# A change to a kernel

A Trainium2 kernel in raw Bass. Each change is traced through the code before it is run; then its result is given, and at the end why.

## The inputs

From the reference program:

~~~python
kernel_name = 'mk_decoder_postln_d1_seqx_r4_195c32'
~~~

The reference program's inputs, by name, type and shape:

~~~text
x: float32 [4, 512, 512]
ctx_1024: float32 [4, 512, 256]
L0_attn_Wq: float32 [512, 512]
L0_attn_Wk: float32 [512, 512]
L0_attn_Wv: float32 [512, 512]
L0_attn_Wo: float32 [512, 512]
L0_attn_lambda_q1: float32 [16]
L0_attn_lambda_k1: float32 [16]
L0_attn_lambda_q2: float32 [16]
L0_attn_lambda_k2: float32 [16]
L0_attn_gamma: float32 [32]
L0_xattn_Wq: float32 [512, 512]
L0_xattn_bq: float32 [512]
L0_xattn_Wk: float32 [256, 512]
L0_xattn_bk: float32 [512]
L0_xattn_Wv: float32 [256, 512]
L0_xattn_bv: float32 [512]
L0_xattn_Wkv_dca: float32 [256, 1024]
L0_xattn_bkv_dca: float32 [1024]
L0_xattn_qn_w: float32 [32]
L0_xattn_qn_b: float32 [32]
L0_xattn_kn_w: float32 [32]
L0_xattn_kn_b: float32 [32]
L0_xattn_kn_dca_w: float32 [32]
L0_xattn_kn_dca_b: float32 [32]
L0_xattn_Wo: float32 [512, 512]
L0_xattn_bo: float32 [512]
L0_ffn_wq_gate: int32 [1408, 512]
L0_ffn_s_gate: float32 [1408]
L0_ffn_wq_up: int32 [1408, 512]
L0_ffn_s_up: float32 [1408]
L0_ffn_wq_down: int32 [512, 1408]
L0_ffn_s_down: float32 [512]
~~~

## The kernel

This version passes the check below. Parts that the changes do not touch are left out, as marked.

~~~python
from contextlib import ExitStack
import concourse.bass as bass
from concourse import mybir
F32 = mybir.dt.float32
F32R = mybir.dt.float32r
I32 = mybir.dt.int32
ALU = mybir.AluOpType
ACT = mybir.ActivationFunctionType
AX_X = mybir.AxisListType.X
ENGINES = [mybir.EngineType.SP, mybir.EngineType.DVE, mybir.EngineType.Activation,
           mybir.EngineType.Pool, mybir.EngineType.PE]
P = 128
B, S, E = 4, 512, 512
H, HW = 16, 32
HD = HW // 2
# ... lines 16 to 19 left out
TT = S // P
EC = E // P
CC = CD // P
FC = HID // P
G = P // HW
# ... lines 25 to 27 left out
BATCHES = 2
LOOP_SEMS = 180
DMA = 16
LN_AND_EXP = "natural_log_exp_and_others"
def loop_over_batch(nc, ctx, names, build, batches=1):
    sems = {n: ctx.enter_context(nc.semaphore(n, num=LOOP_SEMS + i)) for i, n in enumerate(names)}
# ... lines 34 to 37 left out
class Banks:
    def __init__(self, order, tiles, sems):
        self.at = {key: i for i, key in enumerate(order)}
        self.tiles, self.sems = tiles, sems
# ... lines 42 to 50 left out
def three_products(pe, out, weights, moving, first, last):
    (w_hi, w_lo), (m_hi, m_lo) = weights, moving
    pe.matmul(out, w_hi, m_hi, start=first, stop=False)
    pe.matmul(out, w_hi, m_lo, start=False, stop=False)
    return pe.matmul(out, w_lo, m_hi, start=False, stop=last)
def split_weights(nc, ctx, name, sources, width, integers=False, centre=()):
# ... lines 57 to 60 left out
    with ExitStack() as inner:
        raw = inner.enter_context(nc.sbuf_tensor(f"{name}_raw", [P, slots, width], I32 if integers else F32))
        mean = inner.enter_context(nc.sbuf_tensor(f"{name}_mean", [P, slots, width // HW], F32))
# ... lines 64 to 67 left out
        for n, (piece, _) in enumerate(sources):
            where[piece] = (hi[:, n * width:(n + 1) * width], lo[:, n * width:(n + 1) * width])
        with nc.Block() as block:
            @block.sync
            def _(sp):
                for n, (piece, src) in enumerate(sources):
                    if n >= slots:
                        sp.wait_ge(lo_done, n - slots + 1)
                    sp.dma_start(raw[:, n % slots, :], src).then_inc(raw_in[n % slots], DMA)
            @block.scalar
            def _(act):
                for n, (piece, _) in enumerate(sources):
                    if piece in centre:
                        act.wait_ge(centred, 2 * (1 + [p for p, _ in sources if p in centre].index(piece)))
                    act.wait_ge(raw_in[n % slots], DMA * (n // slots + 1))
                    if integers:
                        act.activation(where[piece][0], raw[:, n % slots, :], ACT.Copy,
                                       bias=-ZERO_POINT).then_inc(hi_done, 1)
                    else:
                        act.activation(where[piece][0], raw[:, n % slots, :], ACT.Copy).then_inc(hi_done, 1)
            @block.vector
            def _(dve):
                steps = 0
                for n, (piece, _) in enumerate(sources):
                    dve.wait_ge(raw_in[n % slots], DMA * (n // slots + 1))
                    full = raw[:, n % slots, :]
                    if piece in centre:
                        by_head = full.rearrange("p (h d) -> p h d", d=HW)
                        dve.tensor_reduce(mean[:, n % slots, :], by_head, AX_X, ALU.add).then_inc(centred, 1)
                        steps += 1
                        dve.wait_ge(centred, steps)
                        dve.scalar_tensor_tensor(
                            by_head, mean[:, n % slots, :].unsqueeze(2).broadcast_to([P, width // HW, HW]),
                            -1.0 / HW, by_head, ALU.mult, ALU.add).then_inc(centred, 1)
# ... lines 102 to 104 left out
                    if integers:
                        dve.scalar_tensor_tensor(where[piece][1], full, -ZERO_POINT, where[piece][0].bitcast(F32),
                                                 ALU.add, ALU.subtract).then_inc(lo_done, 1)
# ... lines 108 to 111 left out
def self_projections(nc, t, scratch):
    with ExitStack() as ctx:
        sources = [((m, k), t[m][k * P:(k + 1) * P, :]) for m in ("wq", "wk", "wv") for k in range(EC)]
        w = split_weights(nc, ctx, "w1", sources, E)
        sb = lambda n, shape, dt=F32: ctx.enter_context(nc.sbuf_tensor(n, shape, dt))
# ... lines 117 to 119 left out
        products = sb("rope_products", [P, 2, 4, S])
# ... lines 121 to 123 left out
        psum = [ctx.enter_context(nc.psum_tensor(f"ps1_{n}", [P, S], F32)) for n in range(8)]
# ... lines 125 to 127 left out
            def _(sp):
                sp.dma_start(trig[:, :, :], t["trig"]).then_inc(trig_in, DMA)
                sp.wait_ge(trig_in, DMA)
# ... lines 131 to 137 left out
        def build(block, b, sems):
            bank = Banks(order, psum, sems)
            @block.sync
            def _(sp):
                for k in range(EC):
                    sp.dma_start(x_raw[:, k, :], t["xT"][bass.ds(b, 1), k * P:(k + 1) * P, :]
                                 .rearrange("a p n -> p (a n)")).then_inc(sems[f"x_in{k}"], DMA)
                for n, (m, j) in enumerate(turns):
                    if n == 2:
                        sp.wait_ge(sems["v_done"], TT)
                        sp.dma_start(scratch["v"][bass.ds(b, 1)].rearrange("a p n -> p (a n)"),
                                     v[:, :, :].rearrange("p t n -> p (t n)")).then_inc(sems["v_out_done"], DMA)
                    sp.wait_ge(sems["lo_done"], n + 1)
                    sp.dma_start(scratch[m][bass.ds(b, 1), :, j].rearrange("a k (p e) n -> p (a k) e n", e=2),
                                 parts[:, n % 2].rearrange("p k (e n) -> p k e n", e=2)
                                 ).then_inc(sems[f"parts_out{n % 2}"], DMA)
                sp.wait_ge(sems["v_out_done"], DMA)
                sp.wait_ge(sems["parts_out0"], 2 * DMA)
                sp.wait_ge(sems["parts_out1"], 2 * DMA)
            @block.scalar
            def _(act):
                for k in range(EC):
                    act.wait_ge(sems[f"x_in{k}"], DMA)
                    act.activation(x_hi[:, k, :], x_raw[:, k, :], ACT.Copy).then_inc(sems["x_hi_done"], 1)
                def hi_part(n):
                    act.wait_ge(sems["rotated_ready"], n + 1)
                    if n >= 2:
                        act.wait_ge(sems[f"parts_out{n % 2}"], DMA * (n // 2))
                    act.activation(parts[:, n % 2, 0, :].bitcast(F32R), rotated[:, n % 2, :],
                                   ACT.Copy).then_inc(sems["hi_done"], 1)
                hi_part(0)
                hi_part(1)
                for n in range(TT):
                    act.wait_ge(bank.full(("v", n, 0)), bank.round(("v", n, 0)) + 1)
                    act.activation(v[:, n, :], bank.tile(("v", n, 0))[:, :], ACT.Copy).then_inc(sems["v_done"], 1)
                hi_part(2)
                hi_part(3)
            @block.gpsimd
            def _(pool):
                for n in range(len(turns)):
                    pool.wait_ge(sems["products_ready"], n + 1)
                    if n >= 2:
                        pool.wait_ge(sems["hi_done"], n - 1)
                    pool.tensor_tensor(rotated[:, n % 2, 0:S], products[:, n % 2, 0, :], products[:, n % 2, 1, :],
                                       ALU.subtract)
                    pool.tensor_tensor(rotated[:, n % 2, S:2 * S], products[:, n % 2, 2, :],
                                       products[:, n % 2, 3, :], ALU.add).then_inc(sems["rotated_ready"], 1)
                    pool.wait_ge(sems["hi_done"], n + 1)
                    pool.wait_ge(sems["rotated_ready"], n + 1)
                    pool.tensor_tensor(parts[:, n % 2, 1, :].bitcast(F32R), rotated[:, n % 2, :],
                                       parts[:, n % 2, 0, :], ALU.subtract).then_inc(sems["lo_done"], 1)
            @block.vector
            def _(dve):
                for k in range(EC):
                    dve.wait_ge(sems["x_hi_done"], k + 1)
                    dve.wait_ge(sems[f"x_in{k}"], DMA)
                    dve.tensor_tensor(x_lo[:, k, :], x_raw[:, k, :], x_hi[:, k, :].bitcast(F32),
                                      ALU.subtract).then_inc(sems["x_lo_done"], 1)
                for n, (m, j) in enumerate(turns):
                    even, odd = (m, j, 0), (m, j, 1)
                    if n >= 2:
                        dve.wait_ge(sems["rotated_ready"], n - 1)
                    dve.wait_ge(bank.full(even), bank.round(even) + 1)
                    dve.tensor_tensor(products[:, n % 2, 0, :], bank.tile(even)[:, :], trig[:, 0, :], ALU.mult)
                    dve.tensor_tensor(products[:, n % 2, 2, :], bank.tile(even)[:, :], trig[:, 1, :],
                                      ALU.mult)
                    dve.wait_ge(bank.full(odd), bank.round(odd) + 1)
                    dve.tensor_tensor(products[:, n % 2, 1, :], bank.tile(odd)[:, :], trig[:, 1, :],
                                      ALU.mult)
                    dve.tensor_tensor(products[:, n % 2, 3, :], bank.tile(odd)[:, :], trig[:, 0, :],
                                      ALU.mult).then_inc(sems["products_ready"], 1)
            @block.tensor
            def _(pe):
                for i, key in enumerate(order):
                    m, j, e = key
                    if bank.round(key):
                        pe.wait_ge(sems["products_ready"], i // 2 - 3)
                    for k in range(EC):
                        if i == 0:
                            pe.wait_ge(sems["x_hi_done"], k + 1)
                            pe.wait_ge(sems["x_lo_done"], k + 1)
                        xk = (x_hi[:, k, :], x_lo[:, k, :])
                        if m == "v":
                            xk = tuple(a[:, j * P:(j + 1) * P] for a in xk)
                            mm = three_products(pe, bank.tile(key)[:, :], xk, w["wv", k], k == 0, k == EC - 1)
                        else:
                            c = (2 * j + e) * P
                            wk = tuple(a[:, c:c + P] for a in w["w" + m, k])
                            mm = three_products(pe, bank.tile(key)[:, :], wk, xk, k == 0, k == EC - 1)
                    mm.then_inc(bank.full(key), 1)
        loop_over_batch(nc, ctx, names, build)
def attention(nc, t, scratch, kind):
    cross = kind == "cross"
    NHB = H // G if cross else 2 * H // G
    NH = BATCHES * NHB
    RW = HW if cross else HD
    SCALE = float(RW) ** -0.5
    BIAS = 96
    ROWS = BIAS + (4 if cross else 2)
# ... lines 237 to 248 stand in the diff
        ident = sb("ident", [P, P])
        head_mean = sb("head_mean", [P, P])
        key_rows = sb("key_rows", [P, S])
        neg_max = sb("neg_max", [P, 2, NM])
        m_hi, m_lo = sb("m_hi", [P, 2, P]), sb("m_lo", [P, 2, P])
        log_sum = sb("log_sum", [P, S])
        inv_sum = sb("inv_sum", [P, S])
        first = sb("first", [P, S])
        out = sb("out", [P, 2, S])
        lam = sb("lam", [P, 4, HD])
        lam_sums = sb("lam_sums", [P, 2])
        lam_work = sb("lam_work", [P, 3, HD])
        neg_lam = sb("neg_lam", [P, 1])
        gamma = sb("gamma", [P, 2])
        diff = sb("diff", [P, 2, S])
        mean_sq = sb("mean_sq", [P, 2, S])
        ps_s = [ctx.enter_context(nc.psum_tensor(f"{kind}_ps_s{n}", [P, S], F32)) for n in range(2)]
        ps_t = [ctx.enter_context(nc.psum_tensor(f"{kind}_ps_t{n}", [P, 2 * S], F32)) for n in range(2)]
        ps_o = ctx.enter_context(nc.psum_tensor(f"{kind}_ps_o", [P, S], F32))
        ps_l = ctx.enter_context(nc.psum_tensor(f"{kind}_ps_l", [P, S], F32))
        sem = lambda n: ctx.enter_context(nc.semaphore(f"{kind}_{n}"))
        const_in, const_set, lam_in, lam_done = sem("const_in"), sem("const_set"), sem("lam_in"), sem("lam_done")
        with nc.Block() as block:
            @block.sync
            def _(sp):
                sp.dma_start(ident[:, :], t["ident"]).then_inc(const_in, DMA)
                sp.dma_start(head_mean[:, :], t["head_mean"]).then_inc(const_in, DMA)
                sp.dma_start(key_rows[BIAS:BIAS + 4, :], t["key_rows"]).then_inc(const_in, DMA)
                if not cross:
                    for n, name in enumerate(("lambda_q1", "lambda_k1", "lambda_q2", "lambda_k2")):
                        sp.dma_start(lam[:, n, :], t[name].partition_broadcast(P)).then_inc(lam_in, DMA)
                    sp.dma_start(gamma[:, 0:1], t["gamma"]).then_inc(lam_in, DMA)
                sp.wait_ge(const_in, 3 * DMA)
            @block.vector
            def _(dve):
                dve.memset(ones[:, :], 1.0)
# ... lines 285 to 287 left out
                if cross:
                    dve.wait_ge(const_in, 3 * DMA)
                    for n in range(SLOTS):
                        for u in range(4):
                            dve.tensor_copy(k_stack[BIAS:ROWS, n, u, :], key_rows[BIAS:ROWS, :])
                else:
                    dve.memset(k_stack[BIAS:ROWS, :, :, :].bitcast(F32), 1.0)
                    dve.wait_ge(lam_in, 5 * DMA)
                    for n in range(2):
                        dve.tensor_tensor(lam_work[:, n, :], lam[:, 2 * n, :], lam[:, 2 * n + 1, :],
                                          ALU.mult).then_inc(lam_done, 1)
                    dve.wait_ge(lam_done, 2)
                    dve.tensor_reduce(lam_sums[:, :], lam_work[:, 0:2, :], AX_X, ALU.add).then_inc(lam_done, 1)
                    dve.tensor_scalar(gamma[:, 1:2], gamma[:, 0:1], 1.0 - LAMBDA_INIT, None, ALU.mult)
                    dve.wait_ge(lam_done, 4)
                    dve.scalar_tensor_tensor(neg_lam[:, :], lam_work[:, 2, 1:2], -LAMBDA_INIT, lam_work[:, 2, 0:1],
                                             ALU.add, ALU.subtract)
            @block.scalar
            def _(act):
                if not cross:
                    act.wait_ge(lam_done, 3)
# ... lines 309 to 314 stand in the diff
                u = []
# ... lines 316 to 342 stand in the diff
        NOUT = BATCHES * NOUTB
        assert BATCHES == 2
        NB = 4 if cross else 2
        def build(block, b, sems):
            stack_in = [sems[f"stack_in{n}"] for n in range(SLOTS)]
            bias_in = [sems[f"bias_in{n}"] for n in range(SLOTS)]
            out_stored = [sems[f"out_stored{n}"] for n in range(2)]
            def scratch_of(name, batch):
                rest = " ".join("defg"[:len(scratch[name].shape) - 1])
                return scratch[name].rearrange(f"(i j) {rest} -> i j {rest}", j=BATCHES)[bass.ds(b, 1), batch]
            @block.sync
            def _(sp):
                def gather(h):
                    if h >= SLOTS:
                        sp.wait_ge(sems["shifted_ready"], 2 * TT * (h - SLOTS + 1))
                    batch, hb = divmod(h, NHB)
                    for m, stack, kinds in (("q", q_stack, (0, 0, 1)), ("k", k_stack, (0, 1, 0))):
                        for term, part in enumerate(kinds):
                            if cross:
                                src = scratch_of("c" + m, batch)[:, part, hb]
                            else:
                                r0 = (hb % 4) * 4 * HD
                                src = scratch_of(m, batch)[:, part, hb // 4, r0:r0 + 4 * HD]
                            sp.dma_start(stack[term * RW:(term + 1) * RW, h % SLOTS, :, :].bitcast(F32),
                                         src.rearrange("a (c r) n -> r (a c) n", c=4)
                                         ).then_inc(stack_in[h % SLOTS], DMA)
                def bias(h):
                    sp.wait_ge(sems["scores_read"], use_at["maxima", h] + 1)
                    for n in range(NB):
                        part = (m_hi, m_lo)[n % 2]
                        sp.dma_start(
                            q_stack[BIAS + n:BIAS + n + 1, h % SLOTS, :, :].bitcast(F32)
                            .rearrange("a u (t n) -> a (u t) n", t=TT),
                            part[16 * (n // 2):16 * (n // 2) + 16, h % 2, :]).then_inc(bias_in[h % SLOTS], DMA)
                def store(g):
                    sp.wait_ge(sems["out_done"], g + 1)
                    batch, gb = divmod(g, NOUTB)
                    sp.dma_start(scratch_of("ctx" if cross else "attn", batch)[:, gb]
# ... lines 381 to 383 left out
                for batch in range(BATCHES):
                    sp.dma_start(v[:, batch, :, :].rearrange("p t n -> p (t n)"),
                                 scratch_of("cv" if cross else "v", batch).rearrange("a p n -> p (a n)")
                                 ).then_inc(sems[f"v_in{batch}"], DMA)
# ... lines 388 to 391 left out
                for h in range(NH):
                    if h + SLOTS < NH:
                        gather(h + SLOTS)
                    if h + 2 < NH:
                        bias(h + 2)
                    if not cross and h % 2 == 0 and h:
                        store(h // 2 - 1)
                    if cross and h:
# ... lines 400 to 404 left out
            def _(pe):
                def run(key):
# ... lines 407 to 410 left out
                    if key[0] == "scores":
                        _, h, u, n = key
                        if u == 0 and n == 0:
                            pe.wait_ge(stack_in[h % SLOTS], 6 * DMA * (h // SLOTS + 1))
                        pe.matmul(bank[:, :], q_stack[0:BIAS, h % SLOTS, u, n * P:(n + 1) * P],
                                  k_stack[0:BIAS, h % SLOTS, u, :], start=True, stop=True
                                  ).then_inc(sems["scores_ready"], 1)
                    elif key[0] == "maxima":
                        pe.wait_ge(sems["scores_read"], use_at["scores", key[1], 3, TT - 1] + 1)
                        pe.transpose(bank[0:NM, 0:P], neg_max[:, key[1] % 2, :], ident[:, :]
                                     ).then_inc(sems["scores_ready"], 1)
                    else:
                        pe.wait_ge(sems["squares_done"], key[1] + 1)
                        pe.matmul(bank[:, :], head_mean[:, :], mean_sq[:, 0, :], start=True, stop=True
                                  ).then_inc(sems["scores_ready"], 1)
                def shifted(st, pair):
                    h, c = divmod(st, TT)
                    if c == 0 and pair == 0:
                        pe.wait_ge(bias_in[h % SLOTS], NB * DMA * (h // SLOTS + 1))
                    e = 2 * st + pair
                    if e >= 2:
                        pe.wait_ge(sems["exp_done"], e - 1)
                    for i in range(2):
                        mm = pe.matmul(ps_t[pair][:, i * S:(i + 1) * S],
# ... lines 435 to 489 stand in the diff
            def _(act):
                def inverse(key):
# ... lines 492 to 498 stand in the diff
                        act.wait_ge(sems["output_read"], n)
                    act.activation(inv_sum[:, :], log_sum[:, :], ACT.Exp, scale=-1.0).then_inc(sems["inverse_done"], 1)
                def rms(g):
                    act.wait_ge(sems["scores_read"], use_at["rms", g] + 1)
                    act.activation(mean_sq[:, 0, :], mean_sq[:, 1, :], ACT.Ln).then_inc(sems["rms_log"], 1)
                    act.wait_ge(sems["rms_log"], g + 1)
                    act.activation(mean_sq[:, 1, :], mean_sq[:, 0, :], ACT.Exp, scale=-0.5).then_inc(sems["rms_done"], 1)
                nc.scalar.preload_act_table_set(LN_AND_EXP)
                for st in range(STEPS + 3):
                    if st < STEPS:
                        for pair in range(2):
# ... lines 510 to 517 stand in the diff
                        if key in result_at:
                            inverse(key)
                    if not cross and st % (2 * TT) == 3 and st > 3 and st < STEPS:
# ... lines 521 to 526 stand in the diff
                    i = use_at[key]
                    bank = ps_s[i % 2]
                    dve.wait_ge(sems["scores_ready"], i + 1)
                    if key[0] == "scores":
                        _, h, u, n = key
                        if u == 0 and n == 0 and h >= 2:
                            dve.wait_ge(sems["scores_ready"], use_at["maxima", h - 2] + 1)
                        col = 4 * u + n
                        if cross:
                            dve.tensor_reduce(neg_max[:, h % 2, col:col + 1], bank[:, 0:NK], AX_X, ALU.max,
                                              negate=True)
                            red = dve.tensor_reduce(neg_max[:, h % 2, 16 + col:17 + col], bank[:, NK:S], AX_X,
                                                    ALU.max, negate=True)
                        else:
                            red = dve.tensor_reduce(neg_max[:, h % 2, col:col + 1], bank[:, :], AX_X, ALU.max,
                                                    negate=True)
                        red.then_inc(sems["scores_read"], 1)
                    elif key[0] == "maxima":
                        h = key[1]
                        if h >= 2:
                            dve.wait_ge(bias_in[(h - 2) % SLOTS], NB * DMA * ((h - 2) // SLOTS + 1))
                        dve.tensor_copy(m_hi[0:NM, h % 2, :].bitcast(F32R), bank[0:NM, 0:P]
                                        ).then_inc(sems["turned_hi"], 1)
                        dve.wait_ge(sems["turned_hi"], h + 1)
                        dve.tensor_tensor(m_lo[0:NM, h % 2, :].bitcast(F32R), bank[0:NM, 0:P],
                                          m_hi[0:NM, h % 2, :], ALU.subtract).then_inc(sems["scores_read"], 1)
                    else:
                        g = key[1]
                        if g:
                            dve.wait_ge(sems["out_done"], g)
                        dve.tensor_scalar(mean_sq[:, 1, :], bank[:, :], RMS_EPS, None, ALU.add
                                          ).then_inc(sems["scores_read"], 1)
# ... lines 559 to 565 stand in the diff
                        dve.tensor_tensor(first[:, :], ps_o[:, :], inv_sum[:, :], ALU.mult
                                          ).then_inc(sems["output_read"], 1)
                        return
                    dve.tensor_tensor(diff[:, 0, :], ps_o[:, :], inv_sum[:, :], ALU.mult).then_inc(sems["output_read"], 1)
                def combine(key):
                    n = result_at[key]
                    g = n // 2
                    dve.wait_ge(sems["output_read"], n + 1)
                    if cross:
                        if g >= 2:
                            dve.wait_ge(out_stored[g % 2], DMA * (g // 2))
                        dve.tensor_tensor(out[:, g % 2, :], diff[:, 0, :], first[:, :], ALU.add
                                          ).then_inc(sems["out_done"], 1)
                        return
                    dve.scalar_tensor_tensor(diff[:, 1, :], diff[:, 0, :], neg_lam[:, 0:1], first[:, :],
                                             ALU.mult, ALU.add).then_inc(sems["diff_done"], 1)
# ... lines 582 to 594 left out
                for st in range(STEPS + 3):
                    finished = [key for key in products.get(st - 1, []) if key in result_at]
                    early_ones = list(uses[st]) if st < STEPS else []
                    for key in early_ones[:1]:
# ... lines 599 to 601 left out
                    for key in early_ones[1:]:
                        read(key)
                    for key in finished:
                        if result_at[key] % 2:
                            combine(key)
                    if not cross and st % (2 * TT) == 3 and 3 < st < STEPS:
                        finish(st // (2 * TT) - 1)
                for key in uses[STEPS]:
                    read(key)
                if not cross:
                    finish(NH // 2 - 1)
        if cross:
            last_keys = sb("last_keys", [P, 2, HW])
            masks = sb("masks", [P, 2])
            mask_in, mask_set = sem("mask_in"), sem("mask_set")
            with nc.Block() as block:
                @block.sync
                def _(sp):
                    sp.dma_start(masks[:, :], t["masks"]).then_inc(mask_in, DMA)
                @block.vector
                def _(dve):
                    dve.wait_ge(mask_in, DMA)
                    for n in range(2):
                        dve.tensor_scalar(last_keys[:, n, :], ones[:, :], masks[:, n:n + 1], None, ALU.mult)
        loop_over_batch(nc, ctx, names, build, BATCHES)
def middle(nc, t, scratch):
    with ExitStack() as ctx:
# ... lines 629 to 636 left out
        sb = lambda n, shape, dt=F32: ctx.enter_context(nc.sbuf_tensor(f"m_{n}", shape, dt))
        DEPTH = 4
# ... lines 639 to 659 left out
        psum = [ctx.enter_context(nc.psum_tensor(f"ps3_{n}", [P, S], F32)) for n in range(8)]
# ... lines 661 to 664 left out
            def _(sp):
                for tile, name in ((ident, "ident"), (head_mean, "head_mean"), (centring, "centring"),
                                   (masks, "masks")):
                    sp.dma_start(tile[:, :], t[name]).then_inc(const_in, DMA)
                sp.dma_start(bias_raw[:, :, :], t["head_bias"]).then_inc(const_in, DMA)
                sp.dma_start(affine[:, :], t["head_affine"]).then_inc(const_in, DMA)
                sp.dma_start(bv[:, 0, :], t["xbv"].partition_broadcast(P)).then_inc(const_in, DMA)
                sp.dma_start(bv[:, 1, :], t["xbkv_dca"][E:2 * E].partition_broadcast(P)).then_inc(const_in, DMA)
                sp.wait_ge(const_in, 8 * DMA)
            @block.vector
            def _(dve):
                dve.memset(eps[:, 0:1], LN_EPS)
                dve.memset(eps[:, 1:2], HEAD_EPS)
                dve.wait_ge(bias_ready, 1)
                dve.tensor_copy(bias[:, :, :].rearrange("p n k -> p (n k)"), psum[0][:, 0:3 * EC])
            @block.tensor
            def _(pe):
                pe.wait_ge(const_in, 8 * DMA)
                pe.matmul(psum[0][:, 0:3 * EC], centring[:, :], bias_raw[:, :, :].rearrange("p n k -> p (n k)"),
                          start=True, stop=True).then_inc(bias_ready, 1)
# ... lines 685 to 688 left out
        names = ["a_in", "c_in", "x_in", "a_hi", "a_lo", "c_hi", "c_lo", "z_done", "stats_done", "moments_done",
                 "log_done", "rstd_done", "x1_done", "x1_out", "y_hi_done", "y_lo_done", "centred_done",
                 "squares_done", "head_log", "scale_done", "scaled_done", "normed_done", "hi_done", "lo_done",
                 "parts_out0", "parts_out1", "v_done", "vm_done", "v_out0", "v_out1"] + Banks.names(8)
        def build(block, b, sems):
# ... lines 694 to 699 left out
            def _(sp):
# ... lines 701 to 710 left out
                for n, (m, j) in enumerate(heads):
# ... lines 712 to 723 left out
            def _(act):
# ... lines 725 to 771 left out
                act.activation(log_var[:, :], moments[:, :, 1], ACT.Ln, bias=eps[:, 0:1]).then_inc(sems["log_done"], 1)
                act.wait_ge(sems["log_done"], 1)
# ... lines 774 to 798 left out
            def _(pool):
                for n in range(len(heads)):
                    pool.wait_ge(sems["normed_done"], n + 1)
                    pool.wait_ge(sems["hi_done"], n + 1)
                    pool.tensor_tensor(parts[:, n % 2, 1, :].bitcast(F32R), normed[:, n % 2, :],
                                       parts[:, n % 2, 0, :], ALU.subtract).then_inc(sems["lo_done"], 1)
            @block.vector
            def _(dve):
# ... lines 807 to 819 left out
                for n in range(TT):
                    full(dve, ("wo", n))
                    dve.tensor_tensor(z[:, n, :], bank.tile(("wo", n))[:, :], x_in[:, n, :], ALU.add
# ... lines 823 to 832 left out
                def affine_norm(n):
# ... lines 834 to 841 left out
                    if m == "k":
                        dve.tensor_scalar(normed[:, n % 2, 0:MAIN], centred[:, n % DEPTH, 0:MAIN],
                                          affine[:, 2:3], affine[:, 3:4], ALU.mult, ALU.add)
                        dve.tensor_scalar(normed[:, n % 2, MAIN:S], centred[:, n % DEPTH, MAIN:S],
                                          affine[:, 4:5], affine[:, 5:6], ALU.mult, ALU.add
                                          ).then_inc(sems["normed_done"], 1)
                    else:
                        dve.tensor_scalar(normed[:, n % 2, :], centred[:, n % DEPTH, :],
                                          affine[:, 0:1], affine[:, 1:2], ALU.mult, ALU.add
                                          ).then_inc(sems["normed_done"], 1)
                for n in range(TT + 1):
# ... lines 853 to 857 left out
                    dve.tensor_tensor(v[:, n % 2, :], bank.tile(key)[:, :], bv[:, n // TT, :], ALU.add
# ... lines 859 to 871 left out
            def _(pe):
                for key in order:
# ... lines 874 to 889 left out
                    if m == "wo":
                        for k in range(EC):
                            pe.wait_ge(sems["a_hi"], k + 1)
                            pe.wait_ge(sems["a_lo"], k + 1)
                            rows = tuple(a[:, k, j * P:(j + 1) * P] for a in (y_hi, y_lo))
                            mm = three_products(pe, ps[:, :], rows, w["wo", k], k == 0, k == EC - 1)
                    elif m == "k":
                        pe.wait_ge(sems["c_hi"], CC)
                        pe.wait_ge(sems["c_lo"], CC)
                        for name, a, z in (("xwk", 0, MAIN), ("xwk_dca", MAIN, S)):
                            for k in range(CC):
                                wk = tuple(x[:, j * P:(j + 1) * P] for x in w[name, k])
                                ck = (c_hi[:, k, a:z], c_lo[:, k, a:z])
                                mm = three_products(pe, ps[:, a:z], wk, ck, k == 0, k == CC - 1)
                    elif m == "v":
                        tile, name = (j, "xwv") if j < TT else (TT - 1, "xwv_dca")
                        for k in range(CC):
                            ck = tuple(a[:, k, tile * P:(tile + 1) * P] for a in (c_hi, c_lo))
                            mm = three_products(pe, ps[:, :], ck, w[name, k], k == 0, k == CC - 1)
                    elif m == "turn":
                        pe.wait_ge(sems["x1_done"], TT)
                        for n in range(TT):
                            mm = pe.transpose(ps[:, n * P:(n + 1) * P], x_in[:, n, j * P:(j + 1) * P], ident[:, :])
                    elif m == "q":
                        for k in range(EC):
# ... lines 915 to 917 left out
                            mm = three_products(pe, ps[:, :], wk, (y_hi[:, k, :], y_lo[:, k, :]),
                                                k == 0, k == EC - 1)
                    else:
                        n = heads.index((m[0], j))
                        pe.wait_ge(sems["squares_done"], n + 1)
                        mm = pe.matmul(ps[:, :], head_mean[:, :], squares[:, n % DEPTH, :], start=True, stop=True)
                    mm.then_inc(bank.full(key), 1)
        loop_over_batch(nc, ctx, names, build)
def ffn(nc, t, scratch):
    with ExitStack() as ctx:
# ... lines 928 to 932 left out
        sb = lambda n, shape, dt=F32: ctx.enter_context(nc.sbuf_tensor(f"f_{n}", shape, dt))
# ... lines 934 to 944 left out
        ps_y = [ctx.enter_context(nc.psum_tensor(f"ps5_y{n}", [P, S], F32)) for n in range(TT)]
# ... lines 946 to 949 left out
            def _(sp):
                sp.dma_start(ident[:, :], t["ident"]).then_inc(const_in, DMA)
                sp.dma_start(bo[:, :], t["xbo"].partition_broadcast(P)).then_inc(const_in, DMA)
                sp.dma_start(s_down[:, :], t["sd"].partition_broadcast(P)).then_inc(const_in, DMA)
                sp.dma_start(s_up[:, :, :], t["s_up"]).then_inc(const_in, DMA)
                sp.wait_ge(const_in, 4 * DMA)
            @block.vector
            def _(dve):
                dve.memset(eps[:, :], LN_EPS)
        order = [("turn", k) for k in range(EC)] + [(m, c) for c in range(FC) for m in ("wg", "wu")]
        names = ["a_in", "x_in", "biased", "a_hi", "a_lo", "wo_full", "z_done", "stats_done", "moments_done",
                 "log_done", "rstd_done", "x2_done", "y_hi_done", "y_lo_done", "silu_done", "hidden_done",
                 "h_hi_done", "h_lo_done", "down_done", "y_full", "scaled_done", "out_done",
                 "out_stored"] + Banks.names(4)
        def build(block, b, sems):
# ... lines 965 to 968 left out
            def _(sp):
                sp.dma_start(a_raw[:, :, :], scratch["ctx"][bass.ds(b, 1)].rearrange("a k p n -> p (a k) n")
                             ).then_inc(sems["a_in"], DMA)
                sp.dma_start(x_in[:, :, :], scratch["x1"][bass.ds(b, 1)].rearrange("a (t p) e -> p (a t) e", p=P)
                             ).then_inc(sems["x_in"], DMA)
                sp.wait_ge(sems["out_done"], TT)
                sp.dma_start(t["out"][bass.ds(b, 1)].rearrange("a (t p) e -> p (a t) e", p=P), x_in[:, :, :]
                             ).then_inc(sems["out_stored"], DMA)
                sp.wait_ge(sems["out_stored"], DMA)
            @block.gpsimd
            def _(pool):
                pool.wait_ge(sems["x_in"], DMA)
                for n in range(TT):
                    pool.tensor_tensor(x_in[:, n, :], x_in[:, n, :], bo[:, :], ALU.add).then_inc(sems["biased"], 1)
            @block.scalar
            def _(act):
# ... lines 985 to 987 left out
                def inverse(turn):
                    act.wait_ge(sems["moments_done"], TT * (turn + 1))
                    act.activation(log_var[:, :], moments[:, :, 1], ACT.Ln, bias=eps[:, 0:1]
                                   ).then_inc(sems["log_done"], 1)
                    act.wait_ge(sems["log_done"], turn + 1)
# ... lines 993 to 1009 left out
            def _(dve):
# ... lines 1011 to 1028 left out
                for n in range(TT):
                    dve.wait_ge(sems["wo_full"], n + 1)
                    dve.wait_ge(sems["biased"], n + 1)
                    dve.tensor_tensor(z[:, n, :], ps_y[n][:, :], x_in[:, n, :], ALU.add).then_inc(sems["z_done"], 1)
# ... lines 1033 to 1052 left out
                for n in range(TT):
# ... lines 1054 to 1056 left out
                    dve.tensor_tensor(z[:, n, :], z[:, n, :], x_in[:, n, :], ALU.add).then_inc(sems["z_done"], 1)
# ... lines 1058 to 1060 left out
            def _(pe):
                for n in range(TT):
                    for k in range(EC):
                        pe.wait_ge(sems["a_hi"], k + 1)
                        pe.wait_ge(sems["a_lo"], k + 1)
                        rows = tuple(a[:, k, n * P:(n + 1) * P] for a in (y_hi, y_lo))
                        mm = three_products(pe, ps_y[n][:, :], rows, wo["xwo", k], k == 0, k == EC - 1)
                    mm.then_inc(sems["wo_full"], 1)
                pe.wait_ge(sems["x2_done"], TT)
                for k in range(EC):
                    ps = bank.tile(("turn", k))
                    for n in range(TT):
                        mm = pe.transpose(ps[:, n * P:(n + 1) * P], x_in[:, n, k * P:(k + 1) * P], ident[:, :])
                    mm.then_inc(bank.full(("turn", k)), 1)
                def down(c):
# ... lines 1076 to 1079 left out
                    for n in range(TT):
                        rows = (h_hi[:, c % 2, n * P:(n + 1) * P], h_lo[:, c % 2, n * P:(n + 1) * P])
                        mm = three_products(pe, ps_y[n][:, :], rows, w_down["wd", c], c == 0, c == FC - 1)
                        if c == FC - 1:
                            mm.then_inc(sems["y_full"], 1)
                    if c < FC - 1:
                        mm.then_inc(sems["down_done"], 1)
                for c in range(FC):
                    for i, m in enumerate(("wg", "wu")):
# ... lines 1089 to 1095 left out
                        for k in range(EC):
# ... lines 1097 to 1099 left out
                            mm = three_products(pe, bank.tile(key)[:, :], wk, (y_hi[:, k, :], y_lo[:, k, :]),
                                                k == 0, k == EC - 1)
                        mm.then_inc(bank.full(key), 1)
# ... lines 1103 to 1106 left out
def build(nc, t):
# ... lines 1108 to 1115 left out
    attention(nc, t, scratch, "cross")
    ffn(nc, t, scratch)
def rope_order(np):
    f = np.arange(E).reshape(2, 2, G, 2, PAIRS, 2)
    return f.transpose(0, 5, 1, 3, 2, 4).reshape(E)
def kernel(**inputs):
# ... lines 1122 to 1126 left out
    kv = np.concatenate([a["L0_xattn_Wk"], a["L0_xattn_Wv"]], -1).reshape(CD, H, 2, HW)
    bkv = np.concatenate([a["L0_xattn_bk"], a["L0_xattn_bv"]]).reshape(H, 2, HW)
    head_biases = (a["L0_xattn_bq"], bkv[:, 0].reshape(E), a["L0_xattn_bkv_dca"][:E])
    arrays = {
# ... lines 1131 to 1139 left out
        "gamma": np.tile(a["L0_attn_gamma"], G)[:, None],
        "head_bias": np.stack([v.reshape(EC, P).T for v in head_biases], 1),
        "head_affine": np.stack([np.tile(a["L0_xattn_" + n], G) for n in
# ... lines 1143 to 1151 left out
    arrays["head_mean"] = np.kron(np.eye(G), np.full((HW, HW), 1.0 / HW)).astype(f)
# ... lines 1153 to 1163 left out
    return r.results[0]["result"]
~~~

## The check

Each version is built for the chip and then run in the instruction-level simulator with its race detector on. The run must end, and the outputs must be finite and agree with the reference within bounds. A version can fail by a data race, a semaphore race, a deadlock, NaN or inf, wrong values, a read of memory that it has not written, or a refusal by the build. The simulator fills memory that was never written with NaN and refuses most reads of bytes that still belong to an earlier tile. The race detector takes semaphore waits and drains, with what follows from them, as order. Queue order serves between TensorE's matmuls and transposes, except in the row-tile case below; on another engine it does not order a compute instruction's write after an earlier compute instruction's read, whatever the distance. It also counts as data races, when nothing orders them, two engines on one PSUM bank and 32-partition quadrant, reads included; two matmuls from different row tiles of one tiling mode into one bank and quadrant; and two Pool instructions in which different Q7 cores both read or both write the same 16 partitions, the cores being counted from each operand's start partition. A wait on an engine's compute instruction covers its earlier compute instructions. Most reads of SBUF or PSUM bytes last written under another tensor's name are refused, padding included.

## Change 1, to the kernel above

~~~diff
--- before.py
+++ after.py
@@ -237,12 +237,13 @@
     NK = MAIN if cross else S
     NM = 2 * 16 if cross else 16
     STEPS = NH * TT
-    SLOTS, PB = 4, 3
+    SLOTS, PB = 4, 4
     with ExitStack() as ctx:
         sb = lambda n, shape, dt=F32: ctx.enter_context(nc.sbuf_tensor(f"{kind}_{n}", shape, dt))
         q_stack = sb("q_stack", [P, SLOTS, 4, S], F32R)
         k_stack = sb("k_stack", [P, SLOTS, 4, S], F32R)
         probs = sb("probs", [P, PB, 4, S])
+        partial = sb("partial", [P, 2, 4, S])
         NV = TT + cross
         v = sb("v", [P, BATCHES, NV, E])
         ones = sb("ones", [P, HW])
@@ -309,6 +310,7 @@
                     act.activation(lam_work[:, 2, 0:2], lam_sums[:, :], ACT.Exp).then_inc(lam_done, 1)
         def early(h):
             return [("scores", h, u, n) for u in range(4) for n in range(TT)]
+        SHARE = (0, 6, 9, 12, 16)
         uses = {-1: early(0) + [("maxima", 0)] + early(1) + [("maxima", 1)]}
         for h in range(NH):
             for c in range(TT):
@@ -316,27 +318,27 @@
                 if c == 0 and 2 <= h + 1 < NH:
                     u.append(("maxima", h + 1))
                 if h + 2 < NH:
-                    u += [("scores", h + 2, c, n) for n in range(TT)]
+                    u += early(h + 2)[SHARE[c]:SHARE[c + 1]]
                 if not cross and c == 2 and h % 2 == 0 and h:
                     u.append(("rms", h // 2 - 1))
                 uses[TT * h + c] = u
         uses[STEPS] = [] if cross else [("rms", NH // 2 - 1)]
         use_at = {key: i for i, key in enumerate(k for st in range(-1, STEPS + 1) for k in uses[st])}
-        products = {}
-        for st in range(STEPS + 3):
-            h, c = divmod(st, TT)
+        products = {st: [] for st in range(STEPS + 3)}
+        for h in range(NH):
+            lag = (3, 2, 1) if cross else (1, 1, 1)
+            for c in range(TT - 1):
+                products[TT * h + c + lag[c] - (1 if cross and c else 0)].append(("pv", h, c))
+            products[TT * h + TT] += [("pv", h, TT - 1), ("sum_last", h), ("sum_first", h)]
             if cross:
-                products[st] = [[("pv", h - 1, 3)] if h else [], [("dca", h - 1)] if h else [],
-                                [("pv", h, 0), ("pv", h, 1)], [("pv", h, 2)]][c]
-                products[st] = [p for p in products[st] if p[1] < NH]
-            else:
-                products[st] = [("pv", *divmod(st - 1, TT))] if 1 <= st <= STEPS else []
+                products[TT * h + TT + 1] += [("dca", h), ("dca_sum", h)]
         product_at = {key: i for i, key in enumerate(k for st in range(STEPS + 3) for k in products[st])}
-        results = [k for k in product_at if k[0] == "dca" or k[2] == TT - 1]
+        results = [k for k in product_at if k[0] == "dca" or k[0] == "pv" and k[2] == TT - 1]
         result_at = {key: i for i, key in enumerate(results)}
+        sum_of = {key: ("dca_sum" if key[0] == "dca" else "sum_first", key[1]) for key in results}
         names = ["v_in0", "v_in1", *(f"{n}{i}" for n in ("stack_in", "bias_in") for i in range(SLOTS)),
                  "scores_ready", "scores_read", "turned_hi", "shifted_ready",
-                 "exp_done", "products_done", "log_done", "inverse_done", "output_read",
+                 "exp_done", "added", "products_done", "log_done", "inverse_done", "output_read",
                  "diff_done", "squares_done", "rms_log", "rms_done", "out_done",
                  "out_stored0", "out_stored1"]
         NOUTB = NHB if cross else NHB // 2
@@ -435,55 +437,49 @@
                                        k_stack[0:ROWS, h % SLOTS, 2 * pair + i, c * P:(c + 1) * P],
                                        q_stack[0:ROWS, h % SLOTS, 2 * pair + i, :], start=True, stop=True)
                     mm.then_inc(sems["shifted_ready"], 1)
-                def product(key, part):
-                    h = key[1]
+                def product(key):
+                    kind_of, h = key[:2]
                     batch, hb = divmod(h, NHB)
-                    c = TT - 1 if key[0] == "dca" else key[2]
-                    st = TT * h + c
-                    begins = key[0] == "dca" or c == 0
-                    ends = key[0] == "dca" or c == TT - 1
-                    former = len([k for k in results if product_at[k] < product_at[key]]) if begins else 0
-                    pe.wait_ge(sems["exp_done"], 2 * (st + 1))
-                    if part == "sums":
+                    c = key[2] if kind_of == "pv" else TT - 1
+                    sums = kind_of in ("sum_last", "sum_first", "dca_sum")
+                    begins = kind_of in ("sum_last", "dca_sum", "dca") or kind_of == "pv" and c == 0
+                    ends = kind_of in ("sum_first", "dca_sum", "dca") or kind_of == "pv" and c == TT - 1
+                    if kind_of == "sum_first":
+                        pe.wait_ge(sems["added"], 4 * (h + 1))
+                        moving = partial[:, h % 2]
+                    else:
+                        pe.wait_ge(sems["exp_done"], 2 * (TT * h + c + 1))
+                        moving = probs[:, (TT * h + c) % PB]
+                    if kind_of == "pv" and hb == 0 and c == 0:
+                        pe.wait_ge(sems[f"v_in{batch}"], DMA)
+                    if begins:
+                        former = result_at[("dca", h) if kind_of in ("dca", "dca_sum") else ("pv", h, TT - 1)]
                         if former:
-                            pe.wait_ge(sems["log_done"], former)
-                        for u in range(4):
-                            mm = pe.matmul(ps_l[HW * u:HW * (u + 1), :], key_ones(key, c), probs[:, st % PB, u, :],
-                                           start=begins, stop=ends)
-                        mm.then_inc(sems["products_done"], 1)
-                        return
-                    if key[0] == "pv" and hb == 0 and c == 0:
-                        pe.wait_ge(sems[f"v_in{batch}"], DMA)
-                    if former:
-                        pe.wait_ge(sems["output_read"], former)
-                    tile = TT if key[0] == "dca" else c
+                            pe.wait_ge(sems["log_done" if sums else "output_read"], former)
                     for u in range(4):
-                        head = 4 * hb + u if cross else G * (hb // 2) + u
-                        mm = pe.matmul(ps_o[HW * u:HW * (u + 1), :], v[:, batch, tile, head * HW:(head + 1) * HW],
-                                       probs[:, st % PB, u, :], start=begins, stop=ends)
+                        rows = slice(HW * u, HW * (u + 1))
+                        if sums:
+                            w = ones[:, :]
+                            if cross and kind_of != "sum_first":
+                                w = last_keys[:, 1 if kind_of == "dca_sum" else 0, :]
+                        else:
+                            head = 4 * hb + u if cross else G * (hb // 2) + u
+                            w = v[:, batch, TT if kind_of == "dca" else c, head * HW:(head + 1) * HW]
+                        mm = pe.matmul((ps_l if sums else ps_o)[rows, :], w, moving[:, u, :], start=begins, stop=ends)
                     mm.then_inc(sems["products_done"], 1)
-                def key_ones(key, c):
-                    if not cross or c < TT - 1:
-                        return ones[:, :]
-                    return last_keys[:, 1 if key[0] == "dca" else 0, :]
                 for key in uses[-1]:
                     run(key)
                 for st in range(STEPS + 3):
                     early_ones = list(uses[st]) if st < STEPS else []
-                    for pair in range(2):
-                        if st < STEPS:
-                            shifted(st, pair)
-                        for key in early_ones[pair:pair + 1]:
-                            run(key)
-                    early_ones = early_ones[2:]
-                    for key in products[st]:
-                        for part in ("sums", "values"):
-                            product(key, part)
-                            for early_key in early_ones[:1]:
-                                run(early_key)
-                            early_ones = early_ones[1:]
-                    for key in early_ones:
-                        run(key)
+                    others = ([("shifted", pair) for pair in range(2)] if st < STEPS else []) + products[st]
+                    for n, key in enumerate(others):
+                        if key[0] == "shifted":
+                            shifted(st, key[1])
+                        else:
+                            product(key)
+                        for early_key in early_ones[n * len(early_ones) // len(others):
+                                                    (n + 1) * len(early_ones) // len(others)]:
+                            run(early_key)
                 for key in uses[STEPS]:
                     run(key)
             @block.scalar
@@ -492,7 +488,7 @@
                     n = result_at[key]
                     if n:
                         act.wait_ge(sems["inverse_done"], n)
-                    act.wait_ge(sems["products_done"], 2 * product_at[key] + 1)
+                    act.wait_ge(sems["products_done"], product_at[sum_of[key]] + 1)
                     act.activation(log_sum[:, :], ps_l[:, :], ACT.Ln).then_inc(sems["log_done"], 1)
                     act.wait_ge(sems["log_done"], n + 1)
                     if n:
@@ -510,8 +506,10 @@
                             act.wait_ge(sems["shifted_ready"], 2 * st + pair + 1)
                             if st >= PB and pair == 0:
                                 h, c = divmod(st - PB, TT)
-                                last = ("dca", h) if cross and c == TT - 1 else ("pv", h, c)
-                                act.wait_ge(sems["products_done"], 2 * (product_at[last] + 1))
+                                last = ("pv", h, c) if c < TT - 1 else ("dca_sum" if cross else "sum_last", h)
+                                act.wait_ge(sems["products_done"], product_at[last] + 1)
+                                if c < TT - 1:
+                                    act.wait_ge(sems["added"], 4 * h + (2 if c < 2 else 4))
                             act.activation(probs[:, st % PB, 2 * pair:2 * pair + 2, :].rearrange("p u n -> p (u n)"),
                                            ps_t[pair][:, :], ACT.Exp, scale=SCALE).then_inc(sems["exp_done"], 1)
                     for key in products[st]:
@@ -521,6 +519,21 @@
                         rms(st // (2 * TT) - 1)
                 if not cross:
                     rms(NH // 2 - 1)
+            @block.gpsimd
+            def _(pool):
+                for h in range(NH):
+                    for c in (1, 2):
+                        for pair in range(2):
+                            st = TT * h + c
+                            total = partial[:, h % 2, 2 * pair:2 * pair + 2, :]
+                            pool.wait_ge(sems["exp_done"], 2 * st + pair + 1)
+                            if c == 1 and h >= 2:
+                                pool.wait_ge(sems["products_done"], product_at["sum_first", h - 2] + 1)
+                            if c == 2:
+                                pool.wait_ge(sems["added"], 4 * h + pair + 1)
+                            pool.tensor_tensor(total, probs[:, (st - 1) % PB, 2 * pair:2 * pair + 2, :] if c == 1 else total,
+                                               probs[:, st % PB, 2 * pair:2 * pair + 2, :], ALU.add
+                                               ).then_inc(sems["added"], 1)
             @block.vector
             def _(dve):
                 def read(key):
@@ -559,7 +572,7 @@
                 def normalise(key):
                     n = result_at[key]
                     dve.wait_ge(sems["inverse_done"], n + 1)
-                    dve.wait_ge(sems["products_done"], 2 * (product_at[key] + 1))
+                    dve.wait_ge(sems["products_done"], product_at[key] + 1)
                     if n % 2 == 0:
                         if n:
                             dve.wait_ge(sems["out_done"] if cross else sems["diff_done"], n // 2)
~~~

### Trace

1. The hunks, in order.
   - Constants: `PB` goes from 3 to 4, so `probs` is [128, 4, 4, 512] fp32. A new SBUF tensor `partial` is [128, 2, 4, 512].
   - `SHARE` splits the 16 score uses of a head as 6, 3, 3, 4 over its steps.
   - The `products` schedule is rewritten. Sums get keys `sum_last`, `sum_first`, `dca_sum`. `results` and `sum_of` follow, and a semaphore `added` joins.
   - PE: `product(key)` takes one key, and early uses are spread among the others.
   - ACT: `inverse` and the exp wait use new counts.
   - Pool: a new block adds probs into `partial`.
   - DVE: `normalise` uses a new `products_done` count.

2. Space. `probs` grows by 8 KiB and `partial` takes 16 KiB per partition. The large tensors are 32 + 32 + 32 + 16 + 20 KiB, and the printed rest is about 25 KiB, so near 157 KiB of roughly 208. There is room.

3. `SHARE`. The slices [0:6], [6:9], [9:12], [12:16] cover 16 uses once and in order. `maxima h+1` still stands before the scores of h+2 at c = 0, so the two halves of `neg_max` are reused as before. `use_at` is recomputed from the same lists for PE and DVE.

4. Pool, first trips. h = 0, c = 1, pair 0 waits `exp_done` 3, which covers steps 0 (increments 1, 2) and step 1 pair 0, and writes `partial[:, 0, 0:2]` from probs slots 0 and 1. Pair 1 waits 4. c = 2 waits `exp_done` 5 and `added` 1, then adds slot 2 in place; pair 1 waits 6 and 2. `added` ends at 4. Middle, h = 2: c = 1 waits `sum_first` of h = 0 before overwriting half 0. Operands are fp32 SBUF, legal for Pool, and each core stays on its own 16 partitions. Who writes `partial` before PE reads it? The wait `added` at `4 * (h + 1)` covers all four adds.

5. Can ACT overwrite a probs slot too early? At st = 4 (h = 0, c = 0) it waits for pv(0,0) and `added` 2, both readers of slot 0. At st = 6 the wait is pv(0,2) and `added` 4. At st = 7 it waits `sum_last`, issued after pv(0,3), or in cross `dca_sum`, issued after dca. PE matmuls complete in program order, as the Trainium skill's TensorE page states, so the later one covers the earlier. Every reader is covered.

6. Self attention's schedule: NH = 16, STEPS = 64. With lag 1, pv(h,0), pv(h,1), pv(h,2) go to steps 4h+1, 4h+2, 4h+3, and pv(h,3), `sum_last`, `sum_first` to 4h+4. pv(h,0) has start=True and is first on `ps_o`. `sum_last` starts `ps_l` and `sum_first` ends it. pv(h,0) waits `output_read` h, and `sum_last` waits `log_done` h. The last result, at step 64, is normalised at DVE step 65, inside STEPS + 3. The order is sound here.

7. Is there a deadlock at step 4h+1 in self? PE's pv(h,0) needs DVE's normalise, which follows DVE's first early read. `others` has 3 entries and there are 3 early uses, so n = 0 runs early use 0 ahead of pv. In cross, dca at 4h+5 is preceded by early[0] at n = 1 of 4. Both sides can advance.

8. Cross attention's schedule: NH = 8. The line is `products[TT * h + c + lag[c] - (1 if cross and c else 0)]` with lag (3, 2, 1).
   - c = 0: 4h + 0 + 3 − 0 = 4h + 3.
   - c = 1: 4h + 1 + 2 − 1 = 4h + 2.
   - c = 2: 4h + 2 + 1 − 1 = 4h + 2.

   So pv(h,1) and pv(h,2) are issued at step 4h+2, before pv(h,0) at 4h+3. The old schedule put pv 0 and 1 at 4h+2 and pv 2 at 4h+3.

9. What does the reversed order do? `begins` is still `kind_of == "pv" and c == 0`, so the first two products go to `ps_o` with start=False and the third with start=True. By the PSUM page, `first_mm` clears the bits and overwrites, so the terms of tiles 1 and 2 vanish. The context would hold tiles 0 and 3 only, normalised by a sum over all tiles. The values would be wrong for every head.

10. Does something else come first? The wait against the former result, `pe.wait_ge(sems["log_done" if sums else "output_read"], former)`, stands under `if begins:`, so pv(h,1) and pv(h,2) skip it. Take h = 1. dca(0) is product step 5, and its `ps_o` is read by `normalise` at DVE step 6. On PE, pv(1,1) is also at step 6 and waits only `exp_done` 2·(4+1+1) = 12, that is, the exps of step 5. ACT performs the inverse for dca(0) after those exps, and DVE reads `ps_o` only after `inverse_done`. So nothing holds PE behind DVE's read.

11. Could an indirect wait order it? Before pv(1,1), PE runs `shifted` (waits on `exp_done`) and early use 0 of step 6. The lines of `run` that guard its bank are left out; with two `ps_s` banks, reuse needs only a read two uses back, at step 5. DVE reads early[:1] of step 6 and then apparently normalises (lines 599 to 601 are left out), after that earlier read. pv(1,2) waits `exp_done` 14, the exps of step 6; on ACT these follow the inverse for dca(0), but not DVE's read of it. ACT's own wait on `output_read` in `inverse` concerns the result before. No edge runs from that DVE read to the PE write. It is a TensorE write against a VectorE read, same bank and same quadrants: a data race, repeated each head.

12. h = 0 of cross. pv(0,1) with start=False meets `ps_o` before any start. If the bits are set by earlier matmuls, it accumulates onto bytes left under another name. Whether the check treats that accumulation as a refused read is not settled by the printed lines; it would come earlier in time than the race.

13. Other places. `inverse` waits `sum_first` or `dca_sum`, each the last into `ps_l`. Cross `sum_last` waits `log_done` 2h and `dca_sum` waits 2h + 1, matching `result_at`. dca waits `output_read` 2h + 1. The `added` name is in `names`, with one incrementer. These close.

14. Weighing. The cross schedule issues the starting product third. This yields an unordered PE write against a DVE read of `ps_o` from h = 1 on, on every schedule, and also wrong sums at the end. The detector should report the race before values are compared. A refusal at pv(0,1) and plain wrong values are the alternatives. The forecast is a data race.

Verdict before the run: it fails with a data race (chance of passing: 3 in 100).

### Result

The version read memory that it had not written, or went out of bounds.

~~~text
RuntimeError: Attempt to read data for psum tensor cross_ps_o (id: 27) accessed memory that's potentially conflicting with
  - ps3_6 (line 673, 
~~~

## Trying a fix

Steps 8 and 12 found it. The message refuses a read of `cross_ps_o` (id 27) over bytes of `ps3_6`, line 673, and is cut there: `("pv", 0, 1)` accumulates before `("pv", 0, 0)`. The repair places c = 0 first.

~~~diff
--- before.py
+++ after.py
@@ -327,7 +327,7 @@
         products = {st: [] for st in range(STEPS + 3)}
         for h in range(NH):
-            lag = (3, 2, 1) if cross else (1, 1, 1)
+            lag = (2, 1, 1) if cross else (1, 1, 1)
             for c in range(TT - 1):
-                products[TT * h + c + lag[c] - (1 if cross and c else 0)].append(("pv", h, c))
+                products[TT * h + c + lag[c]].append(("pv", h, c))
             products[TT * h + TT] += [("pv", h, TT - 1), ("sum_last", h), ("sum_first", h)]
             if cross:
~~~

Cross attention now issues pv 0 and pv 1 at step 4h+2 and pv 2 at 4h+3, the steps of the passing kernel. The starting product comes first, and its `output_read` wait also covers the later ones. At 4h+2 early use 0 precedes pv 0, so `normalise` can advance. The remaining risk is the cross pass itself, which never ran its Pool sums and new counts to the end; they close on paper, so a pass is likely. Chance of passing: 88 in 100.

The patched version passed the check.

The run confirms the repaired issue order: the patched version passed the whole check, cross attention included, though it was not run on a chip. The patch cures the fault and adds no wait. `PB` of 4, `partial`, the Pool sums and `SHARE` all stay; only the reversed placement of the cross products is given up. No run tested any of those hunks alone. The printed lines show no other place to mend. The place of `normalise` after DVE's first early read, on which the try's argument rests, is in lines 599 to 601, which are left out.

## Why change 1 failed

The deciding rule stands in the check: most reads of SBUF or PSUM bytes last written under another tensor's name are refused. A matmul without start reads where it accumulates; set bits left by the earlier phase are the likely reason it did here. Before the change, the table put `("pv", h, 0)` first in its step, so `start=True` came first.

A chip would be harmed: the Trainium skill's PSUM page says a matmul without `first_mm` accumulates onto stale data where the bit is set and a later `first_mm` overwrites, so tiles 1 and 2 are lost for each head (not run).

The trace in hindsight. Step 12 reached the very access, then left it open: "Whether the check treats that accumulation as a refused read is not settled by the printed lines". The check's text has the rule, "Most reads of SBUF or PSUM bytes last written under another tensor's name are refused, padding included", and the message shows that the accumulation was taken as such a read. The `ps3_` tensors, eight of one bank each, fill PSUM in `middle`, the earlier phase.

Step 14 then ranked the race of steps 10 and 11, which starts at step 6 of the cross loop, above an access at step 2, although step 12 itself says the refusal would come earlier.

That race and the lost sums of step 9 are plausible, but the failing run stopped before either could show. The patched version has neither: its `("pv", h, 0)` comes first and carries the `output_read` wait and `start=True`.

To carry over. When a change reorders the matmuls of a PSUM accumulation group, list their issue steps for each group and check that the one with `start=True` comes first. If it does not, ask whose bytes the first accumulation reads before ranking later races.
